# Second-level pass: the low-rank term of output quarter C11 in the last product (batch 6) moves from a VectorE add in SBUF to a ScalarE copy and an accumulating DMA onto the output

A Trainium2 kernel in raw Bass, reviewed for correctness before it was run.

## The reference

~~~python
import numpy as np
import jax
import jax.numpy as jnp
def _softmax(x, axis=-1):
    return jax.nn.softmax(x, axis=axis)
def _gelu(x):
    return jax.nn.gelu(x, approximate=True)
def _silu(x):
    return jax.nn.silu(x)
def _sigmoid(x):
    return jax.nn.sigmoid(x)
def _layernorm(x, axis=-1, eps=1e-05):
    m = jnp.mean(x, axis=axis, keepdims=True)
    v = jnp.var(x, axis=axis, keepdims=True)
    return (x - m) / jnp.sqrt(v + eps)
def _scatter_add(tgt, idx, src, axis=0):
    return tgt.at[idx].add(src)
def _segment_sum(src, seg, n):
    return jax.ops.segment_sum(src, seg, n)
kernel_name = 'mk_cond_resid_d2_seqx_r2_b44e0b'
def setup_inputs(seed: int=0):
    np.random.seed(seed)
    _w = jnp.asarray
    def _rec_inputs():
        import jax
        import jax.numpy as jnp
        _rk = jax.random.key(seed)
        x = -0.000125 + 0.9999 * jax.random.normal(jax.random.fold_in(_rk, 1), (8, 512, 2048), jnp.float32)
        _lenS = 512 - jax.random.randint(jax.random.fold_in(_rk, 7), (8,), 0, max(1, 512 // 4) + 1, jnp.int32)
        _lenS2 = 512 - jax.random.randint(jax.random.fold_in(_rk, 8), (8,), 0, max(1, 512 // 4) + 1, jnp.int32)
        itok_B_3_7 = jax.random.randint(jax.random.fold_in(_rk, 11), (8,), 3, 8, jnp.int32)
        itok_B_0_15 = jax.random.randint(jax.random.fold_in(_rk, 12), (8,), 0, 16, jnp.int32)
        return (x, itok_B_3_7, itok_B_0_15)
    x, itok_B_3_7, itok_B_0_15 = _rec_inputs()
    def _L0_cond_setup():
        import jax, jax.numpy as jnp
        import numpy as np
        RANK = 16
        ALPHA = 16.0
        SCALING = ALPHA / RANK
        N_ADAPTERS = 8
        IN_F = 2048
        OUT_F = 2048
        BATCH = 4
        SEQ = 1024
        key = jax.random.key(seed)
        kx, ka, kb, ki = jax.random.split(key, 4)
        x = jax.random.normal(kx, (BATCH, SEQ, IN_F), dtype=jnp.float32)
        A = jax.random.normal(ka, (N_ADAPTERS, OUT_F, RANK), dtype=jnp.float32) * 0.02
        B = jax.random.normal(kb, (N_ADAPTERS, RANK, IN_F), dtype=jnp.float32) * 0.02
        adapter_ids = jax.random.randint(ki, (BATCH,), 0, N_ADAPTERS, dtype=jnp.int32)
        return {'x': x, 'A': A, 'B': B, 'adapter_ids': adapter_ids}
    _L0_cond_all = _L0_cond_setup()
    _L0_cond_in = {k: v for k, v in _L0_cond_all.items() if k in ('A', 'B')}
    del _L0_cond_all
    def _L1_cond_setup():
        import jax, jax.numpy as jnp
        import numpy as np
        SCALING = 16.0 / 16
        key = jax.random.key(seed)
        k1, k2, k3, k4, k5 = jax.random.split(key, 5)
        B, S, D_IN, D_OUT, R, N_ADPT = (8, 1024, 2048, 2048, 16, 16)
        x = jax.random.normal(k1, (B, S, D_IN), dtype=jnp.float32)
        adapter_indices = jax.random.randint(k2, (B,), 0, N_ADPT, dtype=jnp.int32)
        W = jax.random.normal(k3, (D_IN, D_OUT), dtype=jnp.float32) * 0.02
        lora_A = jax.random.normal(k4, (N_ADPT, D_IN, R), dtype=jnp.float32) * 0.02
        lora_B = jax.random.normal(k5, (N_ADPT, R, D_OUT), dtype=jnp.float32) * 0.02
        return {'x': x, 'adapter_indices': adapter_indices, 'W': W, 'lora_A': lora_A, 'lora_B': lora_B}
    _L1_cond_all = _L1_cond_setup()
    _L1_cond_in = {k: v for k, v in _L1_cond_all.items() if k in ('W', 'lora_A', 'lora_B')}
    del _L1_cond_all
    return {'x': x, 'itok_B_3_7': itok_B_3_7, 'itok_B_0_15': itok_B_0_15, 'L0_cond_A': _L0_cond_in['A'], 'L0_cond_B': _L0_cond_in['B'], 'L1_cond_W': _L1_cond_in['W'], 'L1_cond_lora_A': _L1_cond_in['lora_A'], 'L1_cond_lora_B': _L1_cond_in['lora_B']}
def reference(x, itok_B_3_7, itok_B_0_15, L0_cond_A, L0_cond_B, L1_cond_W, L1_cond_lora_A, L1_cond_lora_B):
    import jax
    import jax.numpy as jnp
    def _L0_cond_ref(x, A, B, adapter_ids):
        import jax, jax.numpy as jnp
        import numpy as np
        RANK = 16
        ALPHA = 16.0
        SCALING = ALPHA / RANK
        N_ADAPTERS = 8
        IN_F = 2048
        OUT_F = 2048
        BATCH = 4
        SEQ = 1024
        B_sel = B[adapter_ids]
        A_sel = A[adapter_ids]
        Bx = jnp.einsum('bni,bri->bnr', x, B_sel)
        out = jnp.einsum('bnr,bor->bno', Bx, A_sel)
        return out * SCALING
    def _L1_cond_ref(x, adapter_indices, W, lora_A, lora_B):
        import jax, jax.numpy as jnp
        import numpy as np
        SCALING = 16.0 / 16
        base_out = jnp.einsum('bsi,io->bso', x, W)
        A = lora_A[adapter_indices]
        Bm = lora_B[adapter_indices]
        xr = jnp.einsum('bsi,bir->bsr', x, A)
        lora_out = jnp.einsum('bsr,bro->bso', xr, Bm)
        return base_out + lora_out * SCALING
    x = x + _L0_cond_ref(x, L0_cond_A, L0_cond_B, itok_B_3_7)
    x = x + _L1_cond_ref(x, itok_B_0_15, L1_cond_W, L1_cond_lora_A, L1_cond_lora_B)
    return x
_drawn_inputs = setup_inputs
def setup_inputs(seed=0):
    import zlib
    import numpy as np
    out = dict(_drawn_inputs(seed))
    spreads = {}
    factors = {}
    for name, (base, spread) in spreads.items():
        noise = np.random.default_rng([zlib.crc32(name.encode()), seed]).standard_normal(out[name].shape)
        drawn = base * np.exp(spread * noise) if base else spread * noise
        out[name] = jnp.asarray(drawn.astype(out[name].dtype))
    for name, factor in factors.items():
        out[name] = (out[name] * factor).astype(out[name].dtype)
    return out
~~~

## The kernel before

This version passed the check below.

Parts that the change does not touch are left out, as marked.

~~~python
from contextlib import ExitStack
import concourse.bass as bass
from concourse import mybir
F32 = mybir.dt.float32
F32R = mybir.dt.float32r
I32 = mybir.dt.int32
ALU = mybir.AluOpType
P = 128
P1, P2, P6, P7, P4, P3, P5 = range(7)
PRODUCTS, UNITS = 7, 8
X11, X12, X21, X22 = range(4)
S2, S3, F3, F5 = range(4)
A11, A12, A21, A22 = range(4)
P_PRODUCTS = (P1, P2, P7, P4)
M1, M2, M6, M7, M4, M3, M5 = range(7)
Q1, Q2, Q6, Q5, Q7, Q3, Q4 = range(7)
Q_UNITS = 14
CHAIN = (Q1, Q6, Q7, Q4)
C11, C12, C21, C22 = range(4)
ADDS = {Q1: ((C11, True),), Q2: ((C11, False),), Q6: ((C12, True),), Q5: ((C12, False), (C22, True)),
        Q7: ((C22, False),), Q3: ((C12, False),), Q4: ((C21, True),)}
LAST_OF = {C11: Q2, C12: Q3, C22: Q7, C21: Q4}
W_QUARTER = {Q1: (0, 0), Q2: (0, 1), Q4: (1, 1)}
X_TILE = {Q1: 0, Q2: 1, Q6: 0, Q5: 0, Q7: 2, Q3: 3, Q4: 1}
X_QUARTER = (0, 2, 1, 3)
W_BLOCK = {M1: A11, M2: A12, M4: A22}
W_SUM = {M7: S3, M6: S2, M3: F3, M5: F5}
FIRST_OF = {P1: M1, P2: M2, P7: M7, P6: M6, P4: M4, P3: M3, P5: M5}
X_BLOCK = {M1: (0, 0), M2: (1, 0), M7: (0, 1), M6: (0, 0), M4: (1, 0), M3: (1, 1), M5: (1, 1)}
IN_OF = (M1, M2, M7, M3)
IN_Q = (Q1, Q2, Q7, Q3)
SLOT = {Q1: 0, Q2: 0, Q7: 1, Q3: 1}
GROUP = {M2: (0, 1, 0, 0), M7: (1, 0, 1, 1), M4: (0, 1, 0, 0), M5: (1, 0, 1, 1)}
FIN = {4: (C11, 0), 5: (C11, 1), 9: (C22, 0), 10: (C22, 1), 11: (C12, 0), 12: (C12, 1)}
# ... lines 35 to 38 left out
def one_level(nc, ctx, own, shared, xT, A0n, B0, W, A1, B1, yT):
    NB = shared.ids.shape[2]
    NA0, _, C, R = A0n.shape
    NA1 = B1.shape[0]
    N = xT.shape[5]
    D = C * P
    HC = C // 2
    HD = D // 2
    PAIRS = NB // 4
    LAST = PAIRS * PRODUCTS * UNITS
    BANKS, RAWS, STAGES = 5, 4, 4
# ... lines 50 to 68 left out
    FIRST = PRODUCTS * UNITS
# ... lines 70 to 116 left out
    def adds_lr(p, o):
        return {P2: p > 0, P4: p > 0, P3: True, P5: True}.get(o, False)
    js3, js1, js2, js4 = range(4)
    JOB_TILE = {js3: 0, js1: 4, js2: 6, js4: 2}
    JOB_WHEN = {(js3, 0): 4, (js3, 1): 5, (js1, 0): 5, (js2, 0): 6, (js1, 1): 6, (js2, 1): 7, (js4, 0): 8, (js4, 1): 8}
    LAST_READ = {js3: js2, js1: js1, js2: js4, js4: js4}
# ... lines 123 to 127 left out
    PLACES = RAWS + 3 + 4
# ... lines 129 to 151 left out
    def sb(name, shape, dt=F32):
        return own.enter_context(nc.sbuf_tensor(name, shape, dt))
    def sem(name):
        return ctx.enter_context(nc.semaphore(name))
# ... lines 156 to 178 left out
    with ExitStack() as last:
        a0_hi, a0_lo = (last.enter_context(nc.sbuf_tensor(name, [P, HC, P], F32R)) for name in ("a0_hi", "a0_lo"))
        q1 = last.enter_context(nc.sbuf_tensor("q1", [P, 2, N], F32))
    with ExitStack() as last:
        w_more = [last.enter_context(nc.sbuf_tensor(f"w_more{i}", [P, 2, N], F32)) for i in range(3)]
# ... lines 184 to 194 left out
    s2_loaded = [sem(f"s2_loaded{i}") for i in range(3)]
    stage_stored = [sem(f"stage_stored{i}") for i in range(STAGES)]
    u2_stored = [sem(f"u2_stored{g}") for g in range(2)]
    u3_stored = [sem(f"u3_stored{g}") for g in range(2)]
# ... lines 199 to 264 left out
    def stage_free(s):
        return stage_stored[s % STAGES], 16 * (s // STAGES + 1)
    def lr_w_free(i):
        p, b, half, _ = lr_plan[i]
# ... lines 269 to 313 left out
    def gpsimd(pool, early):
# ... lines 315 to 352 left out
        def store_stage(use):
# ... lines 354 to 358 left out
            elif kind == "fix":
                pool.wait_ge(*stage_free(stage_at["c21" if m >= UNITS else "c11", 0, m % UNITS]))
                pool.wait_ge(fix_done, m + 1)
                pool.dma_start(y_at(0, m), stage[s % STAGES][:, :], accum_op=ALU.add
                               ).then_inc(stage_stored[s % STAGES], 16)
                return
            else:
                half = kind == "c21"
                pool.wait_ge(*bank_free(tile(p, P4 if half else P2, m)))
                dst = y_at(2 * p, UNITS * half + m)
            pool.dma_start(dst, stage[s % STAGES][:, :]).then_inc(stage_stored[s % STAGES], 16)
        def store_late_t2(s):
            i, _ = LATE_T2[s]
# ... lines 372 to 610 left out
    def sync_end(sp):
        for s in range(STAGES):
            uses = len(stage_plan[s::STAGES])
            sp.wait_ge(stage_stored[s], 16 * uses)
        for g in range(2):
            sp.wait_ge(u2_stored[g], 64 * PAIRS)
# ... lines 617 to 1013 left out
    def tensor(pe):
# ... lines 1015 to 1026 left out
        def join(b):
# ... lines 1028 to 1033 left out
            else:
                pe.wait_ge(val_ready, b)
            pe.matmul(j_ps[:, :], j_hi[:, :], lrv[:, :], start=True, stop=False)
            pe.matmul(j_ps[:, :], j_lo[:, :], lrv[:, :], start=False, stop=True).then_inc(join_done, 1)
        def lr_out(p, o, m, out, start):
            b, half = {P2: (0, 0), P4: (0, 1), P3: (1, 0), P5: (1, 1)}[o]
# ... lines 1040 to 1070 left out
        def first_unit():
            pe.wait_ge(w_hi_done, 1)
            pe.wait_ge(x_hi_done, 1)
            for w, x in ((w_hi, b_hi), (w_lo, b_hi), (w_hi, b_lo)):
# ... lines 1075 to 1078 left out
                for t in range(4):
                    for c in range(2):
                        pe.matmul(y_ps[t][:, :], w[0][:, c, t * P:(t + 1) * P], x[:, c, :],
                                  start=(c == 0 and w is w_hi and x is b_hi), stop=False)
        def wake():
            pe.wait_ge(eye_done, 2)
# ... lines 1085 to 1087 left out
        for n in range(LAST):
# ... lines 1089 to 1097 left out
            for t in range(4):
# ... lines 1099 to 1110 left out
                if j == 3 and in_group:
                    last = lr_out(p, o, m, bank, False)
                if j == 3:
                    last.then_inc(tile_done, 1)
# ... lines 1115 to 1148 left out
    part.late_t2_stored, part.LATE_T2S = late_t2_stored, len(LATE_T2)
    part.u2_stored, part.u3_stored, part.stage_stored, part.stage_plan = u2_stored, u3_stored, stage_stored, stage_plan
    part.region_free, part.RAWS = region_free, RAWS
    part.IN_X12, part.IN_X11, part.JOB = IN_X12, IN_X11, {Q7: js3, Q5: js1, Q6: js2, Q3: js4}
    part.product_of = {mo: o for o, mo in FIRST_OF.items()}
    return part
def two_level(nc, ctx, own, shared, first, xT, B0, W, A1, yT):
    NB = shared.ids.shape[2]
    NA0, NA1 = B0.shape[0], A1.shape[0]
    R = B0.shape[3]
    N = xT.shape[5]
    C = 16
    LAST = 7 * Q_UNITS
    TMPS, WEIGHTS, SLOTS = 4, 2, 2
    F = first.LAST
# ... lines 1164 to 1167 left out
    LAST_Q = LAST // 2 - 1
    LAST_PARTS = ((0, 2), (2, 1), (3, 1))
# ... lines 1170 to 1175 left out
    def finish(n):
        mo, u = at(n)
        return FIN[u] if n >= 0 and mo == M5 and u in FIN else None
    def has_eye(q):
        return q // 7 in (M1, M4) and q % 7 in (Q1, Q4)
    def x_kept(mo, i):
        return i == 3 and mo in (M7, M5)
    def x_worked(mo, i):
        return mo in (M7, M4, M5)
    def early_sums(n):
        if not 0 <= n < LAST:
            return []
        mo, u = at(n)
        out = []
        if u == 0 and x_worked(mo, 1):
            out.append(("xq", mo, 1))
        if u == 4:
            out.append(("t1", mo))
        return out
    def late_sums(n):
        if not 0 <= n < LAST:
            return []
        mo, u = at(n)
        out = []
        if mo < M5:
            for v, i in ((8, 0), (10, 2), (12, 3)):
                if u == v and x_worked(mo + 1, i):
                    out.append(("xq", mo + 1, i))
            if u == 13:
                out.append(("t3", mo + 1))
        if n == 0:
            out.append(("t3", M1))
        if u == 1:
            out.append(("t2", mo))
        if u == 2:
            out.append(("t4", mo))
        return out
    eye_at = {2 * q - 2: q for q in range(49) if has_eye(q) and q}
    eye_no = {q: i + 1 for i, q in enumerate(q for q in range(49) if has_eye(q))}
    def evicts(n, part):
        if part == 0:
            n -= 1
        if not 0 <= n < LAST:
            return []
        po = n % Q_UNITS // 2
        q, h = n // 2, n % 2
        if po in CHAIN and n < LAST - 1:
            return [(q, 2 * h, 2, c, begins) for c, begins in ADDS[po]] if part == 0 else []
        return [(q, 2 * h + 1 - part, 1, c, begins) for c, begins in ADDS[po]]
    def by_act(q, begins):
        return begins and product(q)[0] in (M1, M4, M5) and q != LAST_Q
    fix_plan = [(4 + i // 4, i % 4 * 2, unit(*at)) for i, at in enumerate(
        ((M6, 4), (M6, 6), (M6, 8), (M6, 10), (M3, 2), (M3, 4), (M3, 7), (M3, 9)))]
    FIXES = len(fix_plan)
    fix_at = {use[:2]: f for f, use in enumerate(fix_plan)}
    lr_tiles = []
    for mo, pair in ((M4, 0), (M5, 1)):
        for c, po in ((C11, Q2), (C12, Q3), (C21, Q4)):
            for t in range(4):
                lr_tiles.append((unit(mo, 2 * po + t // 2), t % 2, "bank", batch(pair, c % 2), 8 + 4 * (c // 2) + t))
        for t in range(4):
            lr_tiles.append((unit(mo, 7 + (t + 1) // 2), (t + 1) % 2, "stage", batch(pair, 1), 12 + t))
    for c, place in ((C11, 6), (C22, 10), (C12, 18), (C21, 22)):
        for t in range(4):
            lr_tiles.append((unit(M5, (place + t) // 2), (place + t) % 2, "u2", batch(1, c % 2), 4 * (c // 2) + t))
    for b, m, n in fix_plan:
        lr_tiles += [(n, t, "hbm", b, m + t) for t in range(2)]
    lr_tiles.sort()
    lr_no = {use[3:]: s for s, use in enumerate(lr_tiles)}
    def lr_here(n, part, *kinds):
        return [s for s, use in enumerate(lr_tiles) if use[:2] == (n, part) and use[2] in kinds]
    def lr_to_read(n, part, *kinds):
        return lr_here(n, 0, *kinds) if part else lr_here(n - 1, 1, *kinds)
    lr_plan = []
    for b, mq in dict.fromkeys((use[3], use[4] // 4) for use in lr_tiles):
        tiles = [lr_no[b, 4 * mq + t] for t in range(4)]
        lr_plan.append((b, mq, lr_tiles[min(tiles)][0], max(tiles)))
    lr_index = {use[:2]: i for i, use in enumerate(lr_plan)}
    lr_split_at = {}
    for i, use in enumerate(lr_plan):
        lr_split_at.setdefault(use[2] - 2, []).append(i)
    lr_split_of = {i: n for n, uses in lr_split_at.items() for i in uses}
    less_no = {i: v + 1 for v, i in enumerate(i for i, use in enumerate(lr_plan) if use[0] > 5 and use[1] < 2)}
    lr_bank, lr_before, last_in = {}, {}, [None, None]
    for s, use in enumerate(lr_tiles):
        if use[2] != "bank":
            bank = len(lr_bank) % 2 if use[0] >= unit(M5, 3) else 0
            lr_bank[s], lr_before[s] = bank, last_in[bank]
            last_in[bank] = s
    side_no = {s: i + 1 for i, s in enumerate(s for s, use in enumerate(lr_tiles) if use[2] in ("stage", "u2"))}
    copy_no = {s: i + 1 for i, s in enumerate(s for s, use in enumerate(lr_tiles) if use[2] == "hbm")}
    tmp_plan, tmp_when = [], []
    for n in range(LAST):
        for late, keys in enumerate((early_sums(n), late_sums(n))):
            for key in keys:
                if key[0] == "xq":
                    for j in range(2):
                        tmp_plan.append((*key[1:], j))
                        tmp_when.append((n, late))
    tmp_at = {key: e for e, key in enumerate(tmp_plan)}
    U3_TMPS = [e % TMPS for e in range(len(tmp_plan) - 4, len(tmp_plan) - 2)]
    tmp_issue, when = {}, (unit(M1, 6), 0)
    for e, (mo, i, j) in enumerate(tmp_plan):
        when = max(when, tmp_when[e - TMPS] if e >= TMPS else when, (0, 0))
        tmp_issue.setdefault(when, []).append(e)
    x_sum_no = {}
    for n in range(LAST):
        for key in early_sums(n) + late_sums(n):
            x_sum_no[key] = len(x_sum_no) + 1
    d_no, a_no = {}, {}
    for n in range(LAST + 2):
        for part in (0, 1):
            for q, t, _, c, begins in evicts(n, part):
                table = a_no if by_act(q, begins) else d_no
                table[q, t, c] = len(table) + 1
    stage_uses = {}
    for mo in range(7):
        for c in (C11, C12, C22, C21):
            if mo in GROUP and (mo, c) != (M5, C21):
                for h in range(2):
                    stage_uses.setdefault((GROUP[mo][c], h), []).append((mo, c))
    fin_no = {}
    for n in range(LAST + 1):
        if finish(n):
            fin_no[finish(n)] = len(fin_no) + 1
    for t, _ in LAST_PARTS:
        fin_no[t] = len(fin_no) + 1
    def stage_stores(mo, c, h):
        uses = stage_uses[GROUP[mo][c], h]
        return sum(1 + (o == M7) for o, _ in uses[:uses.index((mo, c)) + 1])
    in_no, in_at = {}, {}
# ... lines 1307 to 1315 left out
    for key in in_no:
        in_slot_no.setdefault(SLOT[key[1]], []).append(key)
    join_at = {unit(M6, 0): 0, unit(M6, 2): 1, unit(M3, 13): 2, unit(M5, 1): 3}
    j_split_at = {unit(M2, 12): 0, unit(M6, 1): 1, unit(M3, 11): 2, unit(M5, 0): 3}
    lrv_at = {unit(M2, 12): 0, unit(M3, 12): 1}
    val_split_at = {n + 1: i for n, i in join_at.items()}
    join_unit = {i: n for n, i in join_at.items()}
# ... lines 1323 to 1327 left out
    def sb(name, shape, dt=F32):
        return own.enter_context(nc.sbuf_tensor(name, shape, dt))
    def sem(name):
        return ctx.enter_context(nc.semaphore("q_" + name))
# ... lines 1332 to 1351 left out
    PAIR_AT = (5, 2)
# ... lines 1353 to 1358 left out
    fix_stored = [sem(f"fix_stored{i}") for i in range(SLOTS)]
    stage_stored = [[sem(f"stage_stored{g}{h}") for h in range(2)] for g in range(2)]
    u_stored = [sem(f"u_stored{c}") for c in range(4)]
    in_loaded = [sem(f"in_loaded{i}") for i in range(2)]
    lr_loaded = [sem(f"lr_loaded{i}") for i in range(2)]
# ... lines 1364 to 1409 left out
    def stage_free(mo, c, h):
        g = GROUP[mo][c]
        uses = stage_uses[g, h]
        i = uses.index((mo, c))
        if not i:
            return [(w_ready, F)] + first.region_free(2 * g + h)
        return [(stage_stored[g][h], 16 * stage_stores(*uses[i - 1], h))]
    def tmp_free(e):
        return x_summed, x_sum_no[("xq", *tmp_plan[e][:2])]
# ... lines 1419 to 1426 left out
    def r_ready(r):
        if r < 2:
            return [first.bank_free(first.tile(1, P5, 5))] if r == 0 else [(val_ready, JOINS)]
# ... lines 1430 to 1441 left out
    def added_before(q, t, count, c, begins):
        mo, po = product(q)
        if not begins:
            before = max(o for o in ADDS if o < po and c in [d for d, _ in ADDS[o]])
            return evicted(product_at(mo, before), 2 * (t // 2) if before in CHAIN else t + count - 1, c)
        base = {M2: M1, M6: M1, M7: M6, M3: M6}.get(mo)
        return None if base is None else quarter_done(base, c, t + count - 1)
    def bank_of(q, t, count):
# ... lines 1450 to 1455 left out
    def in_weights(mo, po):
        return (2 if mo in (M2, M3) else 0) + (po in (Q2, Q3))
    def in_sum_count(mo, po):
        return SLOT[po] + (0 if mo in (M1, M2) else 2)
    def u3_tile(t, count):
        return tmp[U3_TMPS[t // 2]][:, t % 2:t % 2 + count, :]
# ... lines 1462 to 1469 left out
    def lr_read(s):
        return (lr_copied, copy_no[s]) if s in copy_no else (lr_added, side_no[s])
    def sides(mo, c, h, in_stage):
        b = batch(int(mo == M5), c % 2)
        return lr_added, side_no[lr_no[b, 8 * in_stage + 4 * (c // 2) + 2 * h + 1]]
    def y_at(b, m):
# ... lines 1476 to 1478 left out
    def gpsimd(pool):
# ... lines 1480 to 1483 left out
        def load_in(b):
            slot = b % 2
            if b > 5:
                pool.wait_ge(in_ready, INS + in_no[M2, Q3 if slot else Q2])
            for which, src, a in ((0, B0, id0(b)), (1, A1, id1(b))):
                pool.dma_start(in_raw[slot][:, which, :, :, :].rearrange("p k c r -> p (k c) r"),
                               src[bass.ds(a, 1), :, :, :].rearrange("a p c r -> (a p) c r")
                               ).then_inc(in_loaded[slot], 16)
        def load_lr(i):
            b, mq = lr_plan[i][:2]
            if i == 0:
                pool.wait_ge(lr_ready, LRS)
                for pair in first.region_free(first.RAWS + 2):
                    pool.wait_ge(*pair)
            if i >= 2:
                pool.wait_ge(lr_ready, LRS + i - 1)
            pool.dma_start(lr_raw[:, i % 2, :],
                           lrw[b, :, mq * N:(mq + 1) * N].unsqueeze(0).broadcast_to([4, 2 * R, N])
                           ).then_inc(lr_loaded[i % 2], 16)
            if i in less_no:
                if less_no[i] > 2:
                    pool.wait_ge(lr_less_done, less_no[i] - 2)
                pool.dma_start(lr_more[:, less_no[i] % 2, :],
                               lrw[b, :, (mq + 2) * N:(mq + 3) * N].unsqueeze(0).broadcast_to([4, 2 * R, N])
                               ).then_inc(lr_more_loaded[less_no[i] % 2], 16)
        def load_j(v):
            slot = v % 2
            if v > 1:
                pool.wait_ge(j_ready, JOINS + v - 1)
            else:
                pool.wait_ge(j_base_done, 2)
            b = 4 + v
            src = g_kept[b * R:(b + 1) * R, b * R:(b + 1) * R].unsqueeze(1).broadcast_to([R, 4, R])
            for s in range(2):
                row = slot * P // 2 + s * R
                pool.dma_start(j_raw[slot][row:row + R, :, 1, :], src).then_inc(j_loaded[slot], 16)
        def store_stage(mo, c, h):
            g, m = GROUP[mo][c], 4 * (c // 2) + 2 * h
            one_pair, other = batch(0, c % 2), batch(1, c % 2)
            tiles, stored = stage[:, g, 2 * h:2 * h + 2, :], stage_stored[g][h]
            pool.wait_ge(*quarter_done(mo, c, 2 * h + 1))
            if mo == M2:
                pool.dma_start(y_at(one_pair, m), tiles).then_inc(stored, 16)
            elif mo == M7:
                pool.dma_start(y_at(other, m + 8), tiles).then_inc(stored, 16)
                pool.dma_start(y_at(one_pair, m + 8), tiles).then_inc(stored, 16)
            else:
                pool.wait_ge(stage_stored[GROUP[M7][c]][h], 16 * stage_stores(M7, c, h))
                pool.dma_start(y_at(other if mo == M5 else one_pair, m + 8), tiles, accum_op=ALU.add
                               ).then_inc(stored, 16)
        def store_fin(c, h):
            pool.wait_ge(fin_done, fin_no[c, h])
            pool.dma_start(y_at(batch(1, c % 2), 4 * (c // 2) + 2 * h), uq[:, c, 2 * h:2 * h + 2, :]
                           ).then_inc(u_stored[c], 16)
        def store_fix(f):
            b, m, _ = fix_plan[f]
            c, h = 2 * (m // 4) + b % 2, m // 2 % 2
            pool.wait_ge(lr_copied, 2 * f + 2)
            pool.wait_ge(stage_stored[GROUP[M2][c]][h], 16 * stage_stores(M2, c, h))
            pool.dma_start(y_at(b, m), fix_tile[f % SLOTS][:, :, :], accum_op=ALU.add
                           ).then_inc(fix_stored[f % SLOTS], 16)
        def early(n):
            if n == F - 13:
                pool.wait_ge(in_ready, INS)
                pool.wait_ge(in_mm_done, IN_MMS)
                pool.wait_ge(join_done, JOINS)
                for i in range(2):
                    pool.memset(in_stk[i][:, :, 1 - i, :, :, :].bitcast(F32), 0.0).then_inc(zero_done, 1)
                load_in(4)
                load_in(5)
        def rest():
            for n in range(LAST + 2):
                mo, u = at(n)
                for f, use in enumerate(fix_plan):
                    if use[2] == n - 1:
                        store_fix(f)
                for q, t, count, c, _ in evicts(n, 0) + evicts(n, 1):
                    qmo, qpo = product(q)
                    if qpo == LAST_OF[c] and (count == 2 or t % 2):
                        if qmo in (M2, M7, M4):
                            store_stage(qmo, c, t // 2)
                if finish(n):
                    store_stage(M5, *finish(n))
                    store_fin(*finish(n))
                if n in (unit(M1, 3), unit(M6, 4)):
                    for v in (0, 1):
                        load_j(v + 2 * (mo == M6))
                if mo == M2 and u in (4, 12):
                    load_in(6 + (u == 12))
                for i in range(len(lr_plan)):
                    if n == (lr_split_of[i - 2] + 1 if i > 1 else unit(M2, 5 + 2 * i)):
                        load_lr(i)
        return early, rest
    def sync(sp):
        def load_x(mo, i):
            c = X_QUARTER[i]
            if mo:
                sp.wait_ge(*x_split_done(7 * (mo - 1) + {0: Q5, 1: Q4, 2: Q7, 3: Q3}[i]))
            elif i in (0, 2):
                sp.wait_ge(x_ready, 4 * (PRODUCTS + (P4 if i else P7)) + 4)
            if not mo and i < 2:
                for t in (2 * i, 2 * i + 1):
                    for pair in first.region_free(first.RAWS + 3 + t, first.IN_X12):
                        sp.wait_ge(*pair)
            half, pair = X_BLOCK[mo]
            src = xT[batch(pair, c % 2), 2 * half + c // 2]
            if mo == M6:
                for j in range(2):
                    sp.wait_ge(first.late_t2_stored[j], 16 * (first.LATE_T2S // 2))
                src = t2_kept[c]
            for j in range(2):
                sp.dma_start(xq[i][:, j, :, :], src[:, j, :, :]).then_inc(x_loaded[i], 16)
        def load_w(q):
            mo, po = product(q)
            if q >= WEIGHTS:
                sp.wait_ge(*w_split_done(q - WEIGHTS))
            else:
                sp.wait_ge(x_ready, 4 * (PRODUCTS + P3) + 4)
            if po in W_QUARTER:
                i, j = W_QUARTER[po]
                if mo in W_SUM:
                    for u in (4 * i + 2 * j, 4 * i + 2 * j + 1):
                        sp.wait_ge(*first.sum_kept(W_SUM[mo], u))
                src = (w_sum[W_SUM[mo]] if mo in W_SUM else W[W_BLOCK[mo]])[2 * i + j]
            else:
                for e in range(2):
# ... lines 1610 to 1628 left out
        def load_u3(h):
            i = U3_TMPS[h]
            sp.wait_ge(*tmp_free(max(range(i, len(tmp_plan), TMPS))))
            sp.wait_ge(stage_stored[GROUP[M7][C21]][h], 16 * stage_stores(M7, C21, h))
            sp.dma_start(tmp[i][:, :, :], y_at(batch(1, C21 % 2), 4 * (C21 // 2) + 2 * h + 8)).then_inc(tmp_loaded[i], 16)
        def early(n):
            if n == F - 14:
# ... lines 1636 to 1645 left out
        def rest():
            for n in range(LAST):
                mo, u = at(n)
                for e in tmp_issue.get((n, 0), []):
                    load_tmp(e)
                if mo < M5 and u in (5, 7, 9, 11):
                    i = {5: 0, 7: 2, 9: 3, 11: 1}[u]
                    if not x_kept(mo + 1, i):
                        load_x(mo + 1, i)
                if n % 2 == 0 and n // 2 + WEIGHTS < 49:
                    load_w(n // 2 + WEIGHTS)
                if n in (unit(M5, 3), unit(M5, 5)):
                    load_u3(u // 4)
                for e in tmp_issue.get((n, 1), []):
                    load_tmp(e)
            for t, count in LAST_PARTS:
                b, m = batch(1, C21 % 2), 4 * (C21 // 2) + t
                tiles = slice(t % 2, t % 2 + count)
                sp.wait_ge(*quarter_done(M5, C21, t))
                sp.dma_start(y_at(b, m + 8)[:, tiles, :], u3_tile(t, count)).then_inc(u_stored[C21], 16)
                sp.wait_ge(fin_done, fin_no[t])
                sp.dma_start(y_at(b, m)[:, tiles, :], uq[:, C21, t:t + count, :]).then_inc(u_stored[C21], 16)
            for g in range(2):
                for h in range(2):
                    sp.wait_ge(stage_stored[g][h], 16 * stage_stores(*stage_uses[g, h][-1], h))
            for s in range(SLOTS):
                sp.wait_ge(fix_stored[s], 16 * len(range(s, FIXES, SLOTS)))
            for c in range(4):
                sp.wait_ge(u_stored[c], 16 * (2 * len(LAST_PARTS) if c == C21 else 2))
        return early, rest
    def scalar(act):
# ... lines 1677 to 1694 left out
        def evict(q, t, count, c, begins):
# ... lines 1696 to 1699 left out
            else:
                wait(stage_free(mo, c, t // 2))
            act.copy(one(uq[:, c], t, count) if mo == M1 else one(stage[:, GROUP[mo][c]], t, count),
                     bank_of(q, t, count)).then_inc(a_evicted, 1)
        def in_split(mo, po):
# ... lines 1705 to 1742 left out
        def lr_copy(s):
            f, t = fix_at[lr_tiles[s][3], lr_tiles[s][4] // 2 * 2], lr_tiles[s][4] % 2
            act.wait_ge(lr_mm_done, s + 1)
            if t == 0:
                if f >= SLOTS:
                    act.wait_ge(fix_stored[f % SLOTS], 16 * (f // SLOTS))
                elif f == 0:
                    for i, stored in enumerate(first.stage_stored):
                        act.wait_ge(stored, 16 * len(first.stage_plan[i::len(first.stage_stored)]))
            act.copy(fix_tile[f % SLOTS][:, t, :], lr_out(s)).then_inc(lr_copied, 1)
        def early(n):
# ... lines 1754 to 1787 left out
    def vector(dve):
# ... lines 1789 to 1828 left out
            q, h = divmod(n, 2)
            dve.wait_ge(w_hi_done, F + n + 1)
            dve.tensor_tensor(w_lo[:, h, :, :], w_half(q, h), w_hi[:, h, :, :].bitcast(F32),
                              ALU.subtract).then_inc(w_ready, 1)
        def x_split(q, j):
            slot = 2 * (q % 2) + j
            dve.wait_ge(x_hi_done, X0 + 2 * q + j + 1)
            dve.tensor_tensor(b_lo[:, slot, :, :], xq[x_use(q)[0]][:, j, :, :], b_hi[:, slot, :, :].bitcast(F32),
                              ALU.subtract).then_inc(x_ready, 1)
        def evict(q, t, count, c, begins):
            if q == LAST_Q:
                add_last(t, count)
                return
            mo, po = product(q)
            dve.wait_ge(tile_done, F + 4 * q + t + count)
            before = added_before(q, t, count, c, begins)
            if before:
                dve.wait_ge(*before)
            for other, _ in ADDS[q % 7]:
                if (q, t, other) in a_no:
                    dve.wait_ge(*evicted(q, t, other))
            target = stage[:, GROUP[mo][c]] if mo in GROUP else uq[:, c]
            if begins and mo in (M2, M7):
                for pair in stage_free(mo, c, t // 2):
                    dve.wait_ge(*pair)
            if begins and mo == M3:
                dve.wait_ge(*evicted(product_at(M7, po), t, c))
            if mo in (M4, M5) and po == Q7:
                dve.wait_ge(*sides(mo, c, t // 2, True))
            if mo == M6:
                dve.tensor_tensor(one(target, t, count), one(target, t, count), bank_of(q, t, count), ALU.subtract
                                  ).then_inc(d_evicted, 1)
                return
            dve.tensor_tensor(one(target, t, count), bank_of(q, t, count), one(uq[:, c] if begins else target, t, count),
                              ALU.add).then_inc(d_evicted, 1)
        def lr_add(s):
            n, _, kind, b, m = lr_tiles[s]
            mo, _ = at(n)
            c, t = 2 * (m // 4 % 2) + b % 2, m % 4
            dve.wait_ge(lr_mm_done, s + 1)
            if kind == "stage":
                dve.wait_ge(*evicted(product_at(mo, Q5), t, c))
                target = stage[:, GROUP[mo][c], t, :]
            else:
                dve.wait_ge(*quarter_done(M3, c, t))
                target = uq[:, c, t, :]
            dve.tensor_tensor(target, lr_out(s), target, ALU.add).then_inc(lr_added, 1)
        def fin(c, h):
            pair = slice(2 * h, 2 * h + 2)
            dve.wait_ge(*quarter_done(M5, c, 2 * h + 1))
            dve.wait_ge(*quarter_done(M3, c, 2 * h + 1))
            dve.wait_ge(*sides(M5, c, h, False))
            dve.tensor_tensor(uq[:, c, pair, :], uq[:, c, pair, :], stage[:, GROUP[M5][c], pair, :], ALU.add
                              ).then_inc(fin_done, 1)
        def add_last(t, count):
            h = t // 2
            dve.wait_ge(tile_done, F + 4 * LAST_Q + t + count)
            dve.wait_ge(tmp_loaded[U3_TMPS[h]], 16 * (len(range(U3_TMPS[h], len(tmp_plan), TMPS)) + 1))
            tile = one(tmp[U3_TMPS[h]], t % 2, count)
            dve.tensor_tensor(tile, bank_of(LAST_Q, t, count), tile, ALU.add).then_inc(d_evicted, 1)
            dve.wait_ge(*quarter_done(M3, C21, t + count - 1))
            dve.wait_ge(*sides(M5, C21, h, False))
            dve.tensor_tensor(one(uq[:, C21], t, count), bank_of(LAST_Q, t, count), one(uq[:, C21], t, count), ALU.add
                              ).then_inc(fin_done, 1)
        def in_sum(mo, po):
            slot, pair = SLOT[po], mo == M7
            dve.wait_ge(in_loaded[slot], 32 * (pair + 1))
            raw = in_raw[slot]
            if slot:
                last = dve.tensor_tensor(raw[:, :, 1:4:2, :, :], raw[:, :, 1:4:2, :, :], raw[:, :, 0:4:2, :, :],
                                         ALU.add)
                if pair:
                    stepped(last)
            if pair:
                last = dve.tensor_tensor(raw[:, :, 2:4, :, :], raw[:, :, 2:4, :, :], raw[:, :, 0:2, :, :], ALU.add)
            last.then_inc(in_summed, 1)
        def in_split(mo, po):
            slot = SLOT[po]
            dve.wait_ge(in_hi_done, IN_HIS + in_no[mo, po])
            dve.tensor_tensor(in_stk[slot][:, :, slot, :, 1, :],
                              in_raw[slot][:, :, in_weights(mo, po), :, :].rearrange("p w c r -> p c w r"),
                              in_stk[slot][:, :, slot, :, 0, :].bitcast(F32), ALU.subtract).then_inc(in_ready, 1)
        def lr_less(i):
            dve.wait_ge(lr_loaded[i % 2], 16 * (i // 2 + 1))
            slot = less_no[i] % 2
            dve.wait_ge(lr_more_loaded[slot], 16 * ((less_no[i] + 1) // 2))
            dve.tensor_tensor(lr_raw[:, i % 2, :], lr_raw[:, i % 2, :], lr_more[:, slot, :], ALU.subtract
                              ).then_inc(lr_less_done, 1)
        def lr_split(i):
            dve.wait_ge(lr_hi_done, LRS + i + 1)
            dve.tensor_tensor(lr_w[P // 2:P, i % 4, :], lr_raw[P // 2:P, i % 2, :],
                              lr_w[P // 2:P, i % 4, :].bitcast(F32), ALU.subtract).then_inc(lr_ready, 1)
        def j_split(v):
            dve.wait_ge(j_hi_done, JOINS + v + 1)
            dve.tensor_tensor(j_lo[:, :], j_raw[v % 2][:, :, :, :].rearrange("p c q r -> p (c q r)"),
                              j_hi[:, :].bitcast(F32), ALU.subtract).then_inc(j_ready, 1)
        def lrv_split(v):
            dve.wait_ge(lrv_hi_done, JOINS + v + 1)
            dve.tensor_tensor(lrv_lo[:, :], lr_ps, lrv_hi[:, :].bitcast(F32), ALU.subtract).then_inc(lrv_ready, 1)
        def val_split(i):
            dve.wait_ge(val_hi_done, JOINS + i + 1)
            for c in (1, 3):
                rows = slice(2 * R * c, 2 * R * (c + 1))
# ... lines 1932 to 1994 left out
    def tensor(pe):
# ... lines 1996 to 2006 left out
        def in_mm(mo, po):
            slot = SLOT[po]
            q = product_at(mo, po)
            pe.wait_ge(in_ready, INS + in_no[mo, po])
            begins, ends = mo in (M1, M7) and po == Q1, mo in (M2, M3) and po == Q3
            if begins:
                pe.wait_ge(*((lrv_ready, JOINS + 1) if mo == M7 else first.bank_free(first.tile(1, P5, 6))))
# ... lines 2014 to 2019 left out
        def join(i):
            if i % 2:
                pe.wait_ge(val_ready, JOINS + i)
            else:
                before = [s for s in lr_bank if lr_tiles[s][0] < join_unit[i] and lr_bank[s] == 0]
                pe.wait_ge(*(lr_read(before[-1]) if before else first.bank_free(first.tile(1, P5, 7))))
            pe.wait_ge(lrv_ready, JOINS + i // 2 + 1)
            pe.wait_ge(j_ready, JOINS + i + 1)
            out = p_ps
            pe.matmul(out, j_hi[:, :], lrv_hi[:, :], start=True, stop=False)
            pe.matmul(out, j_lo[:, :], lrv_hi[:, :], start=False, stop=False)
            pe.matmul(out, j_hi[:, :], lrv_lo[:, :], start=False, stop=True).then_inc(join_done, 1)
        def rest():
            for n in range(LAST):
                q, h = divmod(n, 2)
                mo, po = product(q)
                for t in (2 * h, 2 * h + 1):
# ... lines 2037 to 2040 left out
                    elif q == 0:
                        pe.wait_ge(*first.bank_free(first.tile(1, P5, t + 1)))
# ... lines 2043 to 2055 left out
                    for i, (c, w, b) in enumerate(terms):
# ... lines 2057 to 2064 left out
                        last = pe.matmul(out, w[:, h, c, col:col + P], b[:, 2 * (q % 2) + c // 2, c % 2, :],
                                         start=(po in (Q1, Q2, Q5, Q3) and i == 0), stop=(i == 11),
                                         skip_group_check=po in CHAIN or mo in (M4, M5))
                    last.then_inc(tile_done, 1)
                    for s in lr_here(n, t % 2, "stage", "u2", "hbm"):
# ... lines 2070 to 2078 left out
def lora_residual_program(nc, xT, ids, A0n, B0, W, A1, B1, yT):
    NB = ids.shape[2]
    _, _, C, R = A0n.shape
    N = xT.shape[5]
    with ExitStack() as ctx:
        def sb(name, shape, dt=F32):
            return ctx.enter_context(nc.sbuf_tensor(name, shape, dt))
        def hbm(name, shape):
            return nc.dram_tensor(name, shape, F32).ap()
# ... lines 2088 to 2102 left out
        shared.ps = ctx.enter_context(nc.psum_tensor("ps", [P, 8, N], F32))
        shared.ids_loaded = ctx.enter_context(nc.semaphore("ids_loaded"))
        shared.eye_done = ctx.enter_context(nc.semaphore("eye_done"))
# ... lines 2106 to 2134 left out
_INS = ["xT", "ids", "A0n", "B0", "W", "A1", "B1"]
def kernel(x, itok_B_3_7, itok_B_0_15, L0_cond_A, L0_cond_B, L1_cond_W, L1_cond_lora_A, L1_cond_lora_B):
# ... lines 2137 to 2152 left out
    }
    nc = bacc.Bacc("TRN2", target_bir_lowering=False, num_devices=1)
    arrays, args = {}, []
    for name in _INS:
        a = np.ascontiguousarray(laid[name])
        arrays[f"in_{name}"] = a
        args.append(nc.dram_tensor(f"in_{name}", a.shape, mybir.dt.from_np(a.dtype), kind="ExternalInput").ap())
    out = nc.dram_tensor("out_y", (nb * c // 2, P, 2, n), F32, kind="ExternalOutput").ap()
# ... lines 2161 to 2164 left out
~~~

## The change

The change takes four VectorE adds out of product M5, where the low-rank tiles of quarter C11 were added into `uq` before the final sum. The tiles now go the "hbm" way already used for batches 4 and 5: ScalarE copies them from PSUM into `fix_tile`, and GpSimd issues an accumulating DMA onto `y`. `fin` for C11 therefore no longer waits for the low-rank adds. The two new fixes wait on `u_stored` for the plain store of the same rows, and are issued three units after their matmuls so that the queue does not stall.

~~~diff
--- before.py
+++ after.py
@@ -1225,8 +1225,9 @@
     def by_act(q, begins):
         return begins and product(q)[0] in (M1, M4, M5) and q != LAST_Q
     fix_plan = [(4 + i // 4, i % 4 * 2, unit(*at)) for i, at in enumerate(
         ((M6, 4), (M6, 6), (M6, 8), (M6, 10), (M3, 2), (M3, 4), (M3, 7), (M3, 9)))]
+    fix_plan += [(6, 2 * h, unit(M5, 3 + h)) for h in range(2)]
     FIXES = len(fix_plan)
     fix_at = {use[:2]: f for f, use in enumerate(fix_plan)}
     lr_tiles = []
     for mo, pair in ((M4, 0), (M5, 1)):
@@ -1234,9 +1235,9 @@
             for t in range(4):
                 lr_tiles.append((unit(mo, 2 * po + t // 2), t % 2, "bank", batch(pair, c % 2), 8 + 4 * (c // 2) + t))
         for t in range(4):
             lr_tiles.append((unit(mo, 7 + (t + 1) // 2), (t + 1) % 2, "stage", batch(pair, 1), 12 + t))
-    for c, place in ((C11, 6), (C22, 10), (C12, 18), (C21, 22)):
+    for c, place in ((C22, 10), (C12, 18), (C21, 22)):
         for t in range(4):
             lr_tiles.append((unit(M5, (place + t) // 2), (place + t) % 2, "u2", batch(1, c % 2), 4 * (c // 2) + t))
     for b, m, n in fix_plan:
         lr_tiles += [(n, t, "hbm", b, m + t) for t in range(2)]
@@ -1538,9 +1539,12 @@
         def store_fix(f):
             b, m, _ = fix_plan[f]
             c, h = 2 * (m // 4) + b % 2, m // 2 % 2
             pool.wait_ge(lr_copied, 2 * f + 2)
-            pool.wait_ge(stage_stored[GROUP[M2][c]][h], 16 * stage_stores(M2, c, h))
+            if b > 5:
+                pool.wait_ge(u_stored[c], 16 * (h + 1))
+            else:
+                pool.wait_ge(stage_stored[GROUP[M2][c]][h], 16 * stage_stores(M2, c, h))
             pool.dma_start(y_at(b, m), fix_tile[f % SLOTS][:, :, :], accum_op=ALU.add
                            ).then_inc(fix_stored[f % SLOTS], 16)
         def early(n):
             if n == F - 13:
@@ -1554,9 +1558,9 @@
         def rest():
             for n in range(LAST + 2):
                 mo, u = at(n)
                 for f, use in enumerate(fix_plan):
-                    if use[2] == n - 1:
+                    if use[2] == n - (3 if use[0] > 5 else 1):
                         store_fix(f)
                 for q, t, count, c, _ in evicts(n, 0) + evicts(n, 1):
                     qmo, qpo = product(q)
                     if qpo == LAST_OF[c] and (count == 2 or t % 2):
@@ -1876,9 +1880,10 @@
         def fin(c, h):
             pair = slice(2 * h, 2 * h + 2)
             dve.wait_ge(*quarter_done(M5, c, 2 * h + 1))
             dve.wait_ge(*quarter_done(M3, c, 2 * h + 1))
-            dve.wait_ge(*sides(M5, c, h, False))
+            if c != C11:
+                dve.wait_ge(*sides(M5, c, h, False))
             dve.tensor_tensor(uq[:, c, pair, :], uq[:, c, pair, :], stage[:, GROUP[M5][c], pair, :], ALU.add
                               ).then_inc(fin_done, 1)
         def add_last(t, count):
             h = t // 2
~~~

## The check

The check is the build for the chip, then a run in the instruction-level simulator with its race detector on. The run must end, and the outputs must be finite and agree with the reference within bounds. The ways it can end:

A. it passes
B. a data race: two accesses to the same memory (SBUF, PSUM or DRAM) that nothing orders, a PSUM bank conflict among them
C. a semaphore race: a wait that different increments can meet, or an increment or clear that is not ordered with a wait and can change what the wait sees
D. deadlock or hang: instructions wait on each other for ever, whether the build finds the cycle, the simulator stops, or the run times out
E. NaN or inf turns up in an output or on the way
F. wrong values: finite, but they differ from the reference by more than the check allows
G. a read of memory that was never written or still holds another tile's data, or an access out of bounds
H. the build refuses the kernel: no space, an operand or instruction that the hardware rules do not allow, or a check of the builder such as low-precision accumulation
I. the chip stops the program with an error

## The review, before the run

**Plan and counts.** The new entries are `(6, 0, unit(M5, 3))` and `(6, 2, unit(M5, 4))`. Their four tiles land at (3,0), (3,1), (4,0) and (4,1) of M5, exactly where `place` 6 put them as "u2". At (3,0) and (3,1) a "bank" tile also exists, and "bank" sorts before both "hbm" and "u2". So `lr_no`, `lr_plan`, `lr_bank` and `less_no` keep their values. `copy_no` grows to 20, and `side_no` loses four entries but stays in order. No remaining lookup in the code shown needs C11's old side numbers, because `fin` skips `sides` for C11.

**`fix_tile`.** Fixes 8 and 9 wait for `fix_stored[f % SLOTS]` to reach 16 * 4 = 64. Fixes 0, 2, 4, 6 and 1, 3, 5, 7 supply exactly that. `store_fix` waits for `lr_copied` at 18 and 20, matching two copies per fix in ScalarE order. The closing wait follows `FIXES` to 80 per slot. These are safe.

**Values.** `fin` stores `uq + stage` into `y_at(6, 0)` and `y_at(6, 2)`. The weights of (6, 0) still have their counterpart subtracted by `lr_less`. Adding the product in DRAM gives the same sum. No other store writes these rows.

**PSUM.** `lr_read` picks `lr_copied` for the moved tiles, so a later low-rank matmul in the bank waits for ScalarE.

**Stage reuse by C22.** ScalarE starts C22 in stage group 1 at Q5, and `fin` reads C11 there on VectorE. Some of the old order came through `lr_added`, and PE now waits for ScalarE at those tiles. VectorE also feeds PE through `w_ready`. The `w_lo` halves alternate with `n`, so the split for unit 6 very likely follows `fin` of unit 4, and the split for unit 7 follows `fin` of unit 5. The VectorE loop is not shown, so some doubt remains.

**Deadlock.** ScalarE's copies need only old fixes and PE. GpSimd reaches the new fixes after both `store_fin` calls, and VectorE's `fin` no longer depends on the moved tiles. No cycle is visible.

**`u_stored[C11]`: the least trusted place.** Both halves increment one semaphore through `.then_inc(u_stored[c], 16)`. Previously it was read only at the end, at its full count of 32. The change adds `pool.wait_ge(u_stored[c], 16 * (h + 1))`, which is a partial wait of 16 for h = 0.

GpSimd's program order is:
- n = unit(M5, 4): `store_fin(C11, 0)`, +16.
- n = unit(M5, 5): `store_fin(C11, 1)`, +16.
- n = unit(M5, 6): `store_fix(8)`, wait for 16.
- n = unit(M5, 7): `store_fix(9)`, wait for 32.

The delay comes from `use[2] == n - (3 if use[0] > 5 else 1)`. Nothing before the second store waits for the first to land. Its waits are on `quarter_done`, `stage_stored` and `fin_done`, and none carries the first store's completion. Both DMAs can be in flight when fix 8 waits for 16.

The Trainium skill's DMA page says that DMAs on one queue do not complete in order. It also says that two in flight on one semaphore can fill an early count together. So 16 may come from the half-1 store, or from parts of both, while half 0 is still being written. The accumulate onto `y_at(6, 0)` would then overlap that plain write.

The rest of the kernel avoids this. It keeps `stage_stored` per group and half and `fix_stored` per slot, and waits for full totals where two stores share a count. The 32 of fix 9 is a total and is sound. With a delay of 2, fix 8 would precede the second store, because fixes come first in an iteration.

The simulator's timing may well give right numbers, but the race detector should object to the ambiguous wait before the data race that follows from it.

Chances: A 12%, B 9%, C 73%, D 2%, E 0.5%, F 1.5%, G 1%, H 1%, I 0%.

Forecast: C

## The result

The version failed with a semaphore race.

~~~text
SemaphoreRace: Pool (I-1187) waits for semaphore $232 q_u_stored0 >= 16, which can be met by Pool (I-1175) (incremented it to 16) and also by Pool (I-1184) (incremented it to 32): on hardware the wait may pass after either.
~~~

## The repair

A later version passed the same check. Against the failing version:

~~~diff
--- before.py
+++ after.py
@@ -1535,19 +1535,19 @@
         def store_fin(c, h):
             pool.wait_ge(fin_done, fin_no[c, h])
             pool.dma_start(y_at(batch(1, c % 2), 4 * (c // 2) + 2 * h), uq[:, c, 2 * h:2 * h + 2, :]
                            ).then_inc(u_stored[c], 16)
         def store_fix(f):
             b, m, _ = fix_plan[f]
             c, h = 2 * (m // 4) + b % 2, m // 2 % 2
             pool.wait_ge(lr_copied, 2 * f + 2)
             if b > 5:
-                pool.wait_ge(u_stored[c], 16 * (h + 1))
+                pool.wait_ge(u_stored[c], 32)
             else:
                 pool.wait_ge(stage_stored[GROUP[M2][c]][h], 16 * stage_stores(M2, c, h))
             pool.dma_start(y_at(b, m), fix_tile[f % SLOTS][:, :, :], accum_op=ALU.add
                            ).then_inc(fix_stored[f % SLOTS], 16)
         def early(n):
             if n == F - 13:
                 pool.wait_ge(in_ready, INS)
                 pool.wait_ge(in_mm_done, IN_MMS)
                 pool.wait_ge(join_done, JOINS)
~~~

## Why

**The lines.** In `store_fin`, both halves of an output quarter raise one semaphore: `.then_inc(u_stored[c], 16)`. Before the change, the printed code read that semaphore only in the closing wait of `sync`, at its full count, which is 32 for C11. The change adds an earlier reader in `store_fix`: `pool.wait_ge(u_stored[c], 16 * (h + 1))`. For fix 8, `h` is 0, so the wait is for 16 out of a total of 32.

**The order on GpSimd.** `FIN` gives `4: (C11, 0), 5: (C11, 1)`, and the new fixes have `unit(M5, 3 + h)` and run when `use[2] == n - 3`.

- At `unit(M5, 4)`, `store_fin(C11, 0)` is issued. It takes the semaphore to 16.
- At `unit(M5, 5)`, `store_fin(C11, 1)` is issued. It takes the semaphore to 32.
- At `unit(M5, 6)`, fix 8 waits for 16.
- At `unit(M5, 7)`, fix 9 waits for 32.

In the printed code only these two stores raise `u_stored[C11]`, since the increments in `sync` go to `u_stored[C21]`. The message fits this count. The semaphore is `q_u_stored0`, the increment to 16 (I-1175) is the first half's store, the increment to 32 (I-1184) is the second's, and the wait for 16 (I-1187) is fix 8.

When fix 8 waits, both stores have been issued. The second store waits for `fin_done`, and the `store_stage` in front of it waits for `quarter_done` and `stage_stored`. None of these carries the completion of the first `store_fin`. The author's formula treats the first 16 counts as the first half's, but DMAs may finish in either order. The value 16 therefore does not say which half has landed, or that either has in full, and fix 8 needs half 0, because it accumulates onto the same rows `y_at(6, 0)`.

**Why fix 9 was not the subject.** For `h` equal to 1 the formula gives 32, the sum of both stores, so nothing short of both increments in full can meet it. The message names only the wait for 16.

**The repair.** It changes one line: `pool.wait_ge(u_stored[c], 32)`. For fix 9 the value is what it was, so the whole effect is on fix 8. The wait can now pass only when both stores have completed, and one of them is the store to `y_at(6, 0)`. That supplies the order that was missing, so it is a cure and not merely a quieter check.

It adds no deadlock. The waiter, fix 8, stands at `unit(M5, 6)`. The holder of the last 16 counts, `store_fin(C11, 1)`, stands earlier in the same queue, at `unit(M5, 5)`, and does not depend on the fix. The repaired version passed.

The rest of the change stayed as it was: the moved tiles, the `fin` without `sides` for C11, the three-unit delay and the slots of `fix_tile`. Of these, the three-unit delay had a share in the fault, since it puts fix 8 behind the second `store_fin`; the others had none. With the new wait, the pass clears all of them as far as this check goes.

**Other ways, not run.** A semaphore per half, in the manner of `stage_stored[g][h]`, would let fix 8 proceed after half 0 alone. Issuing fix 8 before the second `store_fin` would also leave only one increment able to meet 16.

**Not settled.** The run stopped at the semaphore race. It does not show whether a data race on `y_at(6, 0)` would have been reported next, nor whether the numbers would have been right in the simulator.

## On a chip

Yes, it could do harm on a chip: the Trainium skill's DMA page says that DMAs need not complete in issue order, that two in flight on one semaphore can fill a partial count together, and that an accumulate next to another write of the same bytes can lose one of them. Fix 8 could then run while half 0 is still being written, and the low-rank term or part of the plain store in `y_at(6, 0)` could be lost without an error. This rests on that page and the code; no chip run is shown.

## The review in hindsight

The review forecast C and named the wait that the tool reported. The deciding step was to write out GpSimd's program order with numbers: both `store_fin` calls for C11 come before fix 8, so a wait for 16 out of 32 has two possible sources. It then checked that "Nothing before the second store waits for the first to land", which ruled out an order between the two stores that would have made the wait sound. It also separated fix 9, whose 32 is a total, and the repair keeps that value.

Its remaining doubt, the reuse of the stage tiles by C22, was left open because the VectorE loop is not printed. The repaired version leaves those lines alone and passed, so that doubt did not come true under this check.

## What to carry to other kernels

When a change adds a new reader to an existing semaphore, list every increment that can be in flight at the new wait. A semaphore that was sound when read only at its total may not be sound at a partial count. With two DMAs outstanding, a partial count does not identify which one landed, or show that either has in full, even if one engine issued both in order. Wait for the total of every increment that can be in flight at that wait, give each transfer that must be told apart its own semaphore, or order the later transfer after the counted ones have landed or after the wait.
